# Splitting the last block's output stage between GpSimd and Vector, with filler matmuls in the last block and a reordered recurrence product

A Trainium2 kernel in raw Bass, reviewed for correctness before it was run.

## The reference

~~~python
import numpy as np
import jax
import jax.numpy as jnp
def _softmax(x, axis=-1):
    return jax.nn.softmax(x, axis=axis)
def _gelu(x):
    return jax.nn.gelu(x, approximate=True)
def _silu(x):
    return jax.nn.silu(x)
def _sigmoid(x):
    return jax.nn.sigmoid(x)
def _layernorm(x, axis=-1, eps=1e-05):
    m = jnp.mean(x, axis=axis, keepdims=True)
    v = jnp.var(x, axis=axis, keepdims=True)
    return (x - m) / jnp.sqrt(v + eps)
def _scatter_add(tgt, idx, src, axis=0):
    return tgt.at[idx].add(src)
def _segment_sum(src, seg, n):
    return jax.ops.segment_sum(src, seg, n)
kernel_name = 'mk_cond_resid_d2_seqx_r4_9b525d'
def setup_inputs(seed: int=0):
    np.random.seed(seed)
    _w = jnp.asarray
    def _rec_inputs():
        import jax
        import jax.numpy as jnp
        _rk = jax.random.key(seed)
        x = -0.000125 + 0.9999 * jax.random.normal(jax.random.fold_in(_rk, 1), (8, 256, 256), jnp.float32)
        _lenS = 256 - jax.random.randint(jax.random.fold_in(_rk, 7), (8,), 0, max(1, 256 // 4) + 1, jnp.int32)
        _lenS2 = 256 - jax.random.randint(jax.random.fold_in(_rk, 8), (8,), 0, max(1, 256 // 4) + 1, jnp.int32)
        cond_1024 = -0.00493535 + 1.00056 * jax.random.normal(jax.random.fold_in(_rk, 11), (8, 256), jnp.float32)
        return (x, cond_1024)
    x, cond_1024 = _rec_inputs()
    def _L0_cond_setup():
        import jax, jax.numpy as jnp
        import numpy as np
        def _lstm(x, h0, Wx, Wh, b):
            H = h0.shape[1]
            xW = jnp.einsum('ntd,dk->ntk', x, Wx) + b
            c0 = jnp.zeros_like(h0)
            def step(carry, xw_t):
                prev_h, prev_c = carry
                a = xw_t + prev_h @ Wh
                i = jax.nn.sigmoid(a[:, :H])
                f = jax.nn.sigmoid(a[:, H:2 * H])
                o = jax.nn.sigmoid(a[:, 2 * H:3 * H])
                g = jnp.tanh(a[:, 3 * H:])
                next_c = f * prev_c + i * g
                next_h = o * jnp.tanh(next_c)
                return ((next_h, next_c), next_h)
            _, hs = jax.lax.scan(step, (h0, c0), jnp.swapaxes(xW, 0, 1))
            return jnp.swapaxes(hs, 0, 1)
        key = jax.random.key(seed)
        k_x, k_h0, k_wx, k_wh = jax.random.split(key, 4)
        N, T, D, H = (64, 128, 256, 256)
        x = jax.random.normal(k_x, (N, T, D), dtype=jnp.float32)
        h0 = jax.random.normal(k_h0, (N, H), dtype=jnp.float32)
        Wx = jax.random.normal(k_wx, (D, 4 * H), dtype=jnp.float32) / jnp.sqrt(jnp.float32(D))
        Wh = jax.random.normal(k_wh, (H, 4 * H), dtype=jnp.float32) / jnp.sqrt(jnp.float32(H))
        b = jnp.zeros((4 * H,), dtype=jnp.float32)
        return {'x': x, 'h0': h0, 'Wx': Wx, 'Wh': Wh, 'b': b}
    _L0_cond_all = _L0_cond_setup()
    _L0_cond_in = {k: v for k, v in _L0_cond_all.items() if k in ('Wx', 'Wh', 'b')}
    del _L0_cond_all
    def _L1_cond_setup():
        import jax, jax.numpy as jnp
        import numpy as np
        IN_FEATURES = 256
        OUT_FEATURES = 256
        BATCH = 32
        SEQ = 256
        EPS = 1e-08
        key = jax.random.key(seed)
        k1, k2, k3 = jax.random.split(key, 3)
        Efou = jax.random.normal(k1, (BATCH, SEQ, IN_FEATURES), dtype=jnp.float32)
        y = jax.random.normal(k2, (BATCH, IN_FEATURES), dtype=jnp.float32)
        weight = jax.random.normal(k3, (IN_FEATURES, OUT_FEATURES), dtype=jnp.float32)
        return {'Efou': Efou, 'y': y, 'weight': weight}
    _L1_cond_all = _L1_cond_setup()
    _L1_cond_in = {k: v for k, v in _L1_cond_all.items() if k in ('weight',)}
    del _L1_cond_all
    return {'x': x, 'cond_1024': cond_1024, 'L0_cond_Wx': _L0_cond_in['Wx'], 'L0_cond_Wh': _L0_cond_in['Wh'], 'L0_cond_b': _L0_cond_in['b'], 'L1_cond_weight': _L1_cond_in['weight']}
def reference(x, cond_1024, L0_cond_Wx, L0_cond_Wh, L0_cond_b, L1_cond_weight):
    import jax
    import jax.numpy as jnp
    def _L0_cond_ref(x, h0, Wx, Wh, b):
        import jax, jax.numpy as jnp
        import numpy as np
        def _lstm(x, h0, Wx, Wh, b):
            H = h0.shape[1]
            xW = jnp.einsum('ntd,dk->ntk', x, Wx) + b
            c0 = jnp.zeros_like(h0)
            def step(carry, xw_t):
                prev_h, prev_c = carry
                a = xw_t + prev_h @ Wh
                i = jax.nn.sigmoid(a[:, :H])
                f = jax.nn.sigmoid(a[:, H:2 * H])
                o = jax.nn.sigmoid(a[:, 2 * H:3 * H])
                g = jnp.tanh(a[:, 3 * H:])
                next_c = f * prev_c + i * g
                next_h = o * jnp.tanh(next_c)
                return ((next_h, next_c), next_h)
            _, hs = jax.lax.scan(step, (h0, c0), jnp.swapaxes(xW, 0, 1))
            return jnp.swapaxes(hs, 0, 1)
        return _lstm(x, h0, Wx, Wh, b)
    def _L1_cond_ref(Efou, y, weight):
        import jax, jax.numpy as jnp
        import numpy as np
        IN_FEATURES = 256
        OUT_FEATURES = 256
        BATCH = 32
        SEQ = 256
        EPS = 1e-08
        scale = 1.0 / np.sqrt(np.float32(weight.shape[0]))
        ys = y * scale
        d = jax.lax.rsqrt(jnp.einsum('bi,io->bo', ys * ys, weight * weight) + EPS)
        out = jnp.einsum('bsi,io->bso', Efou * ys[:, None, :], weight) * d[:, None, :]
        return out
    x = x + _L0_cond_ref(x, cond_1024, L0_cond_Wx, L0_cond_Wh, L0_cond_b)
    x = x + _L1_cond_ref(x, cond_1024, L1_cond_weight)
    return x
_drawn_inputs = setup_inputs
def setup_inputs(seed=0):
    import zlib
    import numpy as np
    out = dict(_drawn_inputs(seed))
    spreads = {'L0_cond_b': (0.0, 0.1)}
    factors = {}
    for name, (base, spread) in spreads.items():
        noise = np.random.default_rng([zlib.crc32(name.encode()), seed]).standard_normal(out[name].shape)
        drawn = base * np.exp(spread * noise) if base else spread * noise
        out[name] = jnp.asarray(drawn.astype(out[name].dtype))
    for name, factor in factors.items():
        out[name] = (out[name] * factor).astype(out[name].dtype)
    return out
~~~

## The kernel before

This version passed the check below.

~~~python
import concourse.bass as bass
from concourse import mybir
from contextlib import ExitStack
F32 = mybir.dt.float32
F16 = mybir.dt.float16
BF16 = mybir.dt.bfloat16
I32 = mybir.dt.int32
ALU = mybir.AluOpType
ACT = mybir.ActivationFunctionType
AX = mybir.AxisListType
P = 128
BT = 16
GATES = 4
EPS = 1e-8
WIN = 4
L0 = 2
NEWTON = 4
WU = (7, 1)
def lstm_modulated_residual(
    nc: bass.Bass,
    x: bass.AP,
    cond: bass.AP,
    Wx: bass.AP,
    Wh: bass.AP,
    b: bass.AP,
    W1: bass.AP,
    out: bass.AP,
):
    N, T, D = x.shape
    HID = D
    KC = D // P
    NB = T // BT
    G4 = GATES * HID
    assert N * BT == P and D == 2 * P and NB % 2 == 0 and NB >= 6
    HALVES = range(KC)
    IFO = 3 * HID
    ctx = ExitStack()
    with ctx:
        def sb(name, shape, dt=F32):
            return ctx.enter_context(nc.sbuf_tensor(name, shape, dt))
        def pb(name, shape, dt=F32):
            return ctx.enter_context(nc.psum_tensor(name, shape, dt))
        def sem(name):
            return ctx.enter_context(nc.semaphore(name))
        wx_sb = sb("wx_sb", [P, KC, G4])
        wh_sb = sb("wh_sb", [P, KC, G4])
        wh_hi = sb("wh_hi", [P, KC, G4], F16)
        wh_lo = sb("wh_lo", [P, KC, G4], F16)
        w1_sb = sb("w1_sb", [P, KC, D])
        w1_sq = sb("w1_sq", [P, KC, D])
        QUAD = 32
        ROWS = GATES * KC
        bias_rows = sb("bias_rows", [3 * QUAD, P])
        bias_rest = sb("bias_rest", [3 * QUAD, P])
        bias_parts = sb("bias_parts", [3 * QUAD, P], BF16)
        bias_sel = sb("bias_sel", [3 * QUAD, ROWS, P], BF16)
        warm = sb("warm", [P, 512], BF16)
        ident = sb("ident", [P, P])
        row_max = sb("row_max", [P, KC])
        all_max = sb("all_max", [P, KC])
        top = sb("top", [P, 1])
        max_pow2 = sb("max_pow2", [P, 1])
        scale_w = sb("scale_w", [P, 1])
        scale_ifo = sb("scale_ifo", [P, 1])
        scale_g = sb("scale_g", [P, 1])
        unscale = sb("unscale", [P, 1])
        cond_sb = sb("cond_sb", [N, D])
        h0T = sb("h0T", [P, 2, KC, BT, N])
        first_gates = sb("first_gates", [P, KC, GATES, N])
        h0_gates = sb("h0_gates", [P, KC, GATES, N])
        ys = sb("ys", [P, KC, N])
        ys_sq = sb("ys_sq", [P, KC, N])
        ys_rep = sb("ys_rep", [P, KC, BT, N])
        ys_sq_rep = sb("ys_sq_rep", [P, KC, BT, N])
        sq_sum = sb("sq_sum", [P, D])
        half_sum = sb("half_sum", [P, D])
        demod = sb("demod", [P, D])
        demod_sq = sb("demod_sq", [P, D])
        x_in = sb("x_in", [P, 2, D])
        XT = sb("XT", [P, 2, KC, BT, N])
        H_all = sb("H_all", [P, 2, KC, BT, N])
        XR = sb("XR", [P, KC, P])
        R = sb("R", [P, KC, P])
        Z = sb("Z", [P, KC, P])
        y_sb = sb("y_sb", [P, D])
        r_sb = sb("r_sb", [P, D])
        yd_sb = sb("yd_sb", [P, D])
        o_sb = sb("o_sb", [P, 2, D])
        tg = [[sb(f"tg{q}{h}", [P, 4, N]) for h in HALVES] for q in range(2)]
        to = [sb(f"to{q}", [P, KC, N]) for q in range(2)]
        uv = [[sb(f"uv{q}{h}", [P, 2, N]) for h in HALVES] for q in range(2)]
        tc = [[sb(f"tc{q}{h}", [P, N]) for h in HALVES] for q in range(2)]
        H_hi = [sb(f"H_hi{h}", [P, WIN, WIN, N], F16) for h in HALVES]
        H_lo = [sb(f"H_lo{h}", [P, WIN, WIN, N], F16) for h in HALVES]
        ifg_ps = [[pb(f"ifg_ps{q}{h}", [P, 4, BT, N]) for h in HALVES] for q in range(2)]
        o_ps = [pb(f"o_ps{q}", [P, 2 * KC, BT, N]) for q in range(2)]
        turn_ps = pb("turn_ps", [P, 512])
        xT_ps = turn_ps[:, 0:KC * P]
        r_ps = turn_ps[:, KC * P:2 * KC * P]
        y_ps = pb("y_ps", [P, 512])
        condT_ps = y_ps[:, 0:KC * N].rearrange("p (k s) -> p k s", k=KC)
        h0_ps = ifg_ps[1]
        x_loaded = [sem(f"x_loaded{q}") for q in range(2)]
        wx_loaded = sem("wx_loaded")
        wh_loaded = [sem(f"wh_loaded{k}") for k in range(KC)]
        b_loaded = sem("b_loaded")
        w1_loaded = sem("w1_loaded")
        cond_loaded = sem("cond_loaded")
        out_stored = [sem(f"out_stored{q}") for q in range(2)]
        warm_set = sem("warm_set")
        bias_cleared = sem("bias_cleared")
        sel_zero = sem("sel_zero")
        sel_ready = sem("sel_ready")
        ident_zero = sem("ident_zero")
        ident_ready = sem("ident_ready")
        prep = sem("prep")
        max_ready = sem("max_ready")
        allmax_ready = sem("allmax_ready")
        unscale_ready = sem("unscale_ready")
        condT_ready = sem("condT_ready")
        ys_ready = sem("ys_ready")
        h0_cleared = sem("h0_cleared")
        h0_ready = sem("h0_ready")
        h0_summed = sem("h0_summed")
        h0_scaled = sem("h0_scaled")
        first_summed = sem("first_summed")
        wx_scaled = [sem(f"wx_scaled{k}") for k in range(KC)]
        bias_ready = sem("bias_ready")
        scale_ready = sem("scale_ready")
        hi_ready = sem("hi_ready")
        split_ready = sem("split_ready")
        c0_ready = sem("c0_ready")
        ysq_ready = sem("ysq_ready")
        norm_in = sem("norm_in")
        norm_sums = sem("norm_sums")
        sums_copied = sem("sums_copied")
        pool_prep = sem("pool_prep")
        gates_ready = [sem(f"gates_ready{h}") for h in HALVES]
        tg_ready = [sem(f"tg_ready{h}") for h in HALVES]
        o_summed = sem("o_summed")
        uv_ready = [sem(f"uv_ready{h}") for h in HALVES]
        c_ready = [sem(f"c_ready{h}") for h in HALVES]
        tc_ready = [sem(f"tc_ready{h}") for h in HALVES]
        hi_made = [sem(f"hi_made{h}") for h in HALVES]
        full_made = [sem(f"full_made{h}") for h in HALVES]
        lo_made = [sem(f"lo_made{h}") for h in HALVES]
        x_turned = sem("x_turned")
        XT_ready = sem("XT_ready")
        XR_ready = sem("XR_ready")
        R_ready = sem("R_ready")
        Z_ready = sem("Z_ready")
        l1_ready = sem("l1_ready")
        l1_copied = sem("l1_copied")
        yd_ready = sem("yd_ready")
        o_ready = sem("o_ready")
        x_rows = x.rearrange("s t d -> t s d")
        out_rows = out.rearrange("s t d -> t s d")
        w_view = "(k p) n -> p k n"
        XW_CHUNKS = GATES * 3
        block = ctx.enter_context(nc.Block())
        @block.sync
        def _(sp):
            def load_x(n, q):
                sp.dma_start(x_in[:, q, :], x_rows[bass.ds(n * BT, BT)]).then_inc(x_loaded[q], 16)
            def block_io(n, q, first=False, ahead=2):
                if ahead >= 2:
                    sp.wait_ge(x_turned, n + 1)
                    load_x(n + 2, q)
                if not first:
                    sp.wait_ge(o_ready, n)
                    sp.dma_start(out_rows[bass.ds((n - 1) * BT, BT)], o_sb[:, 1 - q, :]).then_inc(out_stored[1 - q], 16)
            for k in range(KC):
                sp.dma_start(wh_sb[:, k, :], Wh[k * P:(k + 1) * P, :]).then_inc(wh_loaded[k], 16)
            sp.wait_ge(bias_cleared, 1)
            for i in range(3):
                sp.dma_start(bias_rows[QUAD * i:QUAD * i + ROWS, :], b.rearrange("(r n) -> r n", n=P)).then_inc(b_loaded, 16)
            sp.dma_start(wx_sb[:], Wx.rearrange(w_view, p=P)).then_inc(wx_loaded, 16)
            load_x(1, 1)
            block_io(0, 0, first=True)
            block_io(1, 1)
            with sp.Fori(1, NB // 2 - 1) as j:
                block_io(2 * j, 0)
                block_io(2 * j + 1, 1)
            block_io(NB - 2, 0, ahead=1)
            block_io(NB - 1, 1, ahead=0)
            sp.wait_ge(o_ready, NB)
            sp.dma_start(out_rows[(NB - 1) * BT:], o_sb[:, 1, :]).then_inc(out_stored[1], 16)
            for q in range(2):
                sp.wait_ge(out_stored[q], 16 * NB // 2)
        @block.scalar
        def _(act):
            act.dma_start(cond_sb[:], cond).then_inc(cond_loaded, 16)
            act.dma_start(x_in[:, 0, :], x_rows[0:BT]).then_inc(x_loaded[0], 16)
            act.dma_start(w1_sb[:], W1.rearrange(w_view, p=P)).then_inc(w1_loaded, 16)
            def copy_xT(n, q, piece):
                w = KC * P // 4
                flat = XT[:, q].rearrange("p k t s -> p (k t s)")
                ins = nc.scalar.mul(flat[:, piece * w:(piece + 1) * w], xT_ps[:, piece * w:(piece + 1) * w], 2.0)
                if piece == 3:
                    ins.then_inc(XT_ready, 1)
            def copy_l1(piece):
                w = D // 4
                at = slice(piece % 4 * w, (piece % 4 + 1) * w)
                if piece < 4:
                    nc.scalar.copy(y_sb[:, at], y_ps[:, at])
                else:
                    ins = nc.scalar.mul(r_sb[:, at], r_ps[:, at], 0.5)
                    if piece == 7:
                        ins.then_inc(l1_copied, 1)
            def side(n, q, s, first=False, ahead=2):
                if first and s == 1:
                    act.wait_ge(norm_sums, 1)
                    nc.scalar.copy(sq_sum[:], y_ps[:, 0:D]).then_inc(sums_copied, 1)
                if not first and 7 <= s < 11:
                    if s == 7:
                        if not isinstance(n, int) or n > 1:
                            act.wait_ge(o_ready, n - 1)
                        act.wait_ge(l1_ready, n)
                    copy_l1(2 * (s - 7))
                    copy_l1(2 * (s - 7) + 1)
                if ahead >= 2 and 12 <= s < 14:
                    if s == 12:
                        act.wait_ge(XR_ready, n + 1)
                        act.wait_ge(x_turned, n + 3)
                    copy_xT(n + 2, q, 2 * (s - 12))
                    copy_xT(n + 2, q, 2 * (s - 12) + 1)
            def steps(n, q, **edge):
                for s in range(BT):
                    r = s % 2
                    very_first = edge.get("first") and s == 0
                    for h in HALVES:
                        act.wait_ge(gates_ready[h], n * BT + s + 1)
                        gates = first_gates[:, h, 0:3] if very_first else ifg_ps[q][h][:, 0:3, s, :]
                        nc.scalar.activation(tg[r][h][:, 0:3, :], gates, ACT.Tanh,
                                             scale=unscale_reg).then_inc(tg_ready[h], 1)
                    act.wait_ge(o_summed, n * BT + s + 1)
                    gates = first_gates[:, :, 3] if very_first else o_ps[q][:, 0:KC, s, :]
                    nc.scalar.activation(to[r][:], gates, ACT.Tanh,
                                         scale=unscale_reg)
                    for h in HALVES:
                        act.wait_ge(c_ready[h], n * BT + s + 1)
                        nc.scalar.activation(tc[r][h][:], tg[1 - r][h][:, 3, :], ACT.Tanh,
                                             scale=0.5).then_inc(tc_ready[h], 1)
                    side(n, q, s, **edge)
            def first_x(n):
                act.wait_ge(x_turned, n + 1)
                for piece in range(4):
                    copy_xT(n, n, piece)
            first_x(0)
            act.wait_ge(wx_loaded, 16)
            act.wait_ge(scale_ready, 1)
            nc.scalar.mul(wx_sb[:, 0, 0:IFO], wx_sb[:, 0, 0:IFO], scale_ifo[:]).then_inc(wx_scaled[0], 1)
            nc.scalar.mul(wx_sb[:, 0, IFO:G4], wx_sb[:, 0, IFO:G4], scale_g[:]).then_inc(wx_scaled[0], 1)
            first_x(1)
            unscale_reg = ctx.enter_context(act.register("unscale_reg"))
            nc.scalar.reg_load(unscale_reg, unscale[0:1, 0:1].bitcast(I32))
            steps(0, 0, first=True)
            steps(1, 1)
            with act.Fori(1, NB // 2 - 1) as j:
                steps(2 * j, 0)
                steps(2 * j + 1, 1)
            steps(NB - 2, 0, ahead=1)
            steps(NB - 1, 1, ahead=0)
        @block.vector
        def _(dve):
            count = [0]
            def done(ins):
                count[0] += 1
                ins.then_inc(prep, 1)
                dve.wait_ge(prep, count[0])
            nc.vector.memset(warm[:], 0.0).then_inc(warm_set, 1)
            nc.vector.memset(bias_rows[:], 0.0).then_inc(bias_cleared, 1)
            nc.vector.memset(h0T[:].rearrange("p v k t s -> p (v k t s)"), 0.0).then_inc(h0_cleared, 1)
            for h in HALVES:
                nc.vector.memset(tg[0][h][:, 3, :], 0.0).then_inc(c0_ready, 1)
                for part in (H_hi, H_lo):
                    nc.vector.memset(part[h][:].rearrange("p w t s -> p (w t s)").bitcast(I32), 0).then_inc(c0_ready, 1)
            dve.wait_ge(condT_ready, 1)
            nc.vector.tensor_scalar(ys[:], condT_ps, float(D) ** -0.5, None, ALU.mult).then_inc(ys_ready, 1)
            dve.wait_ge(h0_cleared, 1)
            for v, factor in enumerate((0.5, 1.0)):
                nc.vector.tensor_scalar(h0T[:, v, :, 0, :], condT_ps, factor, None, ALU.mult).then_inc(h0_ready, 1)
            for k in range(KC):
                dve.wait_ge(wh_loaded[k], 16)
                nc.vector.tensor_reduce(row_max[:, k:k + 1], wh_sb[:, k, :], AX.X, ALU.max,
                                        apply_absolute_value=True).then_inc(max_ready, 1)
            dve.wait_ge(allmax_ready, 1)
            done(nc.vector.tensor_reduce(top[:], all_max[:], AX.X, ALU.max))
            done(nc.vector.tensor_scalar(max_pow2[:].bitcast(I32), top[:].bitcast(I32), 0x7F800000, None, ALU.bitwise_and))
            done(nc.vector.tensor_scalar(unscale[:], max_pow2[:], 2.0 ** -30, 2.0 ** -14, ALU.max, ALU.mult))
            done(nc.vector.reciprocal(scale_w[:], unscale[:]))
            nc.vector.tensor_scalar(scale_ifo[:], scale_w[:], 0.25, None, ALU.mult)
            nc.vector.tensor_scalar(scale_g[:], scale_w[:], 0.5, None, ALU.mult).then_inc(scale_ready, 1)
            dve.wait_ge(scale_ready, 1)
            for cols, scale in ((slice(0, IFO), scale_ifo), (slice(IFO, G4), scale_g)):
                ins = nc.vector.tensor_scalar(wh_hi[:, :, cols], wh_sb[:, :, cols], scale[:], None, ALU.mult)
                ins.then_inc(hi_ready, 1)
            dve.wait_ge(wx_loaded, 16)
            nc.vector.tensor_scalar(wx_sb[:, 1, 0:IFO], wx_sb[:, 1, 0:IFO], scale_ifo[:], None, ALU.mult).then_inc(wx_scaled[1], 1)
            nc.vector.tensor_scalar(wx_sb[:, 1, IFO:G4], wx_sb[:, 1, IFO:G4], scale_g[:], None, ALU.mult).then_inc(wx_scaled[1], 1)
            dve.wait_ge(h0_summed, 1)
            for h in HALVES:
                nc.vector.tensor_scalar(h0_gates[:, h], h0_ps[h][:, :, 0, :], scale_w[:], None, ALU.mult).then_inc(h0_scaled, 1)
            dve.wait_ge(hi_ready, 2)
            for cols, scale in ((slice(0, IFO), scale_ifo), (slice(IFO, G4), scale_g)):
                nc.vector.scalar_tensor_tensor(out=wh_lo[:, :, cols], in0=wh_sb[:, :, cols], scalar=scale[:],
                                               in1=wh_hi[:, :, cols], op0=ALU.mult,
                                               op1=ALU.subtract).then_inc(split_ready, 1)
            dve.wait_ge(h0_scaled, 2)
            for h in HALVES:
                dve.wait_ge(first_summed, h + 1)
                nc.vector.tensor_tensor(first_gates[:, h, 0:3], h0_gates[:, h, 0:3], ifg_ps[0][h][:, 0:3, 0, :],
                                        ALU.add).then_inc(gates_ready[h], 1)
            dve.wait_ge(first_summed, 3)
            nc.vector.tensor_tensor(first_gates[:, :, 3], h0_gates[:, :, 3], o_ps[0][:, 0:KC, 0, :],
                                    ALU.add).then_inc(o_summed, 1)
            def cell(n, h, s):
                r = s % 2
                dve.wait_ge(tg_ready[h], n * BT + s + 1)
                nc.vector.scalar_tensor_tensor(out=uv[r][h][:], in0=tg[r][h][:, 0:2, :], scalar=1.0,
                                               in1=tg[r][h][:, 2:4, :], op0=ALU.add,
                                               op1=ALU.mult).then_inc(uv_ready[h], 1)
                dve.wait_ge(uv_ready[h], n * BT + s + 1)
                nc.vector.scalar_tensor_tensor(out=tg[1 - r][h][:, 3, :], in0=uv[r][h][:, 1, :], scalar=0.5,
                                               in1=uv[r][h][:, 0, :], op0=ALU.mult,
                                               op1=ALU.add).then_inc(c_ready[h], 1)
            def hidden_hi(n, h, s):
                r = s % 2
                dve.wait_ge(tc_ready[h], n * BT + s + 1)
                w = (s + 1) % WIN
                nc.vector.scalar_tensor_tensor(out=H_hi[h][:, w, w, :], in0=to[r][:, h, :], scalar=1.0, in1=tc[r][h][:],
                                               op0=ALU.add, op1=ALU.mult).then_inc(hi_made[h], 1)
            def hidden(n, q, h, s):
                r = s % 2
                nc.vector.scalar_tensor_tensor(out=H_all[:, q, h, s, :], in0=to[r][:, h, :], scalar=1.0, in1=tc[r][h][:],
                                               op0=ALU.add, op1=ALU.mult).then_inc(full_made[h], 1)
            def hidden_lo(n, q, h, s):
                w = (s + 1) % WIN
                dve.wait_ge(full_made[h], n * BT + s + 1)
                nc.vector.tensor_tensor(H_lo[h][:, w, w, :], H_all[:, q, h, s, :], H_hi[h][:, w, w, :],
                                        ALU.subtract).then_inc(lo_made[h], 1)
            def steps(n, q, first=False):
                for s in range(BT):
                    for h in HALVES:
                        cell(n, h, s)
                    if s == 0 and not first and not (isinstance(n, int) and n < 2):
                        dve.wait_ge(R_ready, n - 1)
                    hidden_hi(n, 0, s)
                    hidden(n, q, 0, s)
                    hidden_hi(n, 1, s)
                    hidden(n, q, 1, s)
                    hidden_lo(n, q, 0, s)
                    hidden_lo(n, q, 1, s)
            dve.wait_ge(c0_ready, 3 * KC)
            steps(0, 0, first=True)
            steps(1, 1)
            with dve.Fori(1, NB // 2 - 1) as j:
                steps(2 * j, 0)
                steps(2 * j + 1, 1)
            steps(NB - 2, 0)
            steps(NB - 1, 1)
            dve.wait_ge(XR_ready, NB)
            dve.wait_ge(l1_ready, NB - 1)
            for h in HALVES:
                dve.wait_ge(full_made[h], NB * BT)
            flat = "p k t s -> p (k t s)"
            Rf = R[:].rearrange("p k m -> p (k m)")
            nc.vector.tensor_tensor(Rf, H_all[:, 1].rearrange(flat), XR[:].rearrange("p k m -> p (k m)"),
                                    ALU.add).then_inc(R_ready, 1)
            dve.wait_ge(R_ready, NB)
            nc.vector.tensor_tensor(Z[:].rearrange("p k m -> p (k m)"), Rf, ys_rep[:].rearrange(flat),
                                    ALU.mult).then_inc(Z_ready, 1)
            dve.wait_ge(o_ready, NB - 1)
            dve.wait_ge(out_stored[1], 8 * (NB - 2))
            dve.wait_ge(l1_ready, NB)
            nc.vector.tensor_tensor(yd_sb[:], y_ps[:, 0:D], demod[:], ALU.mult).then_inc(yd_ready, 1)
            dve.wait_ge(yd_ready, NB)
            nc.vector.scalar_tensor_tensor(out=o_sb[:, 1, :], in0=r_ps, scalar=0.5, in1=yd_sb[:], op0=ALU.mult,
                                           op1=ALU.add).then_inc(o_ready, 1)
        @block.gpsimd
        def _(pool):
            nc.gpsimd.memset(ident[:], 0.0).then_inc(ident_zero, 1)
            pool.wait_ge(ident_zero, 1)
            nc.gpsimd.affine_select(out=ident[:], in_=ident[:], compare_op=ALU.not_equal, fill=1.0, base=0,
                                    pattern=[[-1, P]], channel_multiplier=1).then_inc(ident_ready, 1)
            nc.gpsimd.memset(bias_sel[:], 0.0).then_inc(sel_zero, 1)
            pool.wait_ge(sel_zero, 1)
            for g, (rows, factor) in enumerate((((0, 3 * KC), 0.5), ((3 * KC, ROWS), 1.0))):
                for i in range(3):
                    if i > 0:
                        pool.wait_ge(sel_ready, 3 * g + i)
                    part = bias_sel[:, rows[0]:rows[1], :]
                    nc.gpsimd.affine_select(out=part, in_=part, compare_op=ALU.not_equal, fill=factor,
                                            base=-QUAD * i - rows[0], pattern=[[-1, rows[1] - rows[0]], [0, P]],
                                            channel_multiplier=1).then_inc(sel_ready, 1)
            pool.wait_ge(max_ready, KC)
            nc.gpsimd.partition_all_reduce(all_max[:], row_max[:], P, bass.bass_isa.ReduceOp.max).then_inc(allmax_ready, 1)
            count = [0]
            def done(ins):
                count[0] += 1
                ins.then_inc(pool_prep, 1)
                pool.wait_ge(pool_prep, count[0])
            pool.wait_ge(b_loaded, 48)
            done(nc.gpsimd.tensor_copy(bias_parts[:], bias_rows[:]))
            done(nc.gpsimd.tensor_tensor(bias_rest[:], bias_rows[:], bias_parts[:], ALU.subtract))
            second, third = slice(QUAD, 2 * QUAD), slice(2 * QUAD, 3 * QUAD)
            nc.gpsimd.tensor_copy(bias_parts[second, :], bias_rest[second, :])
            done(nc.gpsimd.tensor_copy(bias_parts[third, :], bias_rest[third, :]))
            done(nc.gpsimd.tensor_tensor(bias_rest[third, :], bias_rest[third, :], bias_parts[third, :], ALU.subtract))
            done(nc.gpsimd.tensor_copy(bias_parts[third, :], bias_rest[third, :]))
            pool.wait_ge(scale_ready, 1)
            nc.gpsimd.tensor_scalar(bias_parts[:], bias_parts[:], scale_w[0:3 * QUAD, :], None, ALU.mult).then_inc(bias_ready, 1)
            pool.wait_ge(ys_ready, 1)
            done(nc.gpsimd.tensor_tensor(ys_sq[:], ys[:], ys[:], ALU.mult))
            for k in range(KC):
                nc.gpsimd.tensor_copy(ys_sq_rep[:, k], ys_sq[:, k:k + 1, :].to_broadcast([P, BT, N])).then_inc(norm_in, 1)
            pool.wait_ge(w1_loaded, 16)
            nc.gpsimd.tensor_tensor(w1_sq[:], w1_sb[:], w1_sb[:], ALU.mult).then_inc(norm_in, 1)
            for k in range(KC):
                nc.gpsimd.tensor_scalar(ys_rep[:, k], ys[:, k:k + 1, :].to_broadcast([P, BT, N]), 0.5, None,
                                        ALU.mult).then_inc(ysq_ready, 1)
            def modulate(n, q):
                pool.wait_ge(XT_ready, n + 2)
                for h in HALVES:
                    pool.wait_ge(full_made[h], (n + 1) * BT)
                if not isinstance(n, int) or n > 0:
                    pool.wait_ge(l1_ready, n)
                flat = "p k t s -> p (k t s)"
                Rf = R[:].rearrange("p k m -> p (k m)")
                pool.wait_ge(XR_ready, n + 1)
                nc.gpsimd.tensor_tensor(Rf, H_all[:, q].rearrange(flat), XR[:].rearrange("p k m -> p (k m)"),
                                        ALU.add).then_inc(R_ready, 1)
                pool.wait_ge(R_ready, n + 1)
                nc.gpsimd.tensor_tensor(Z[:].rearrange("p k m -> p (k m)"), Rf, ys_rep[:].rearrange(flat),
                                        ALU.mult).then_inc(Z_ready, 1)
                keep_x(1 - q)
            def keep_x(q):
                nc.gpsimd.tensor_copy(XR[:].rearrange("p k m -> p (k m)"),
                                      XT[:, q].rearrange("p k t s -> p (k t s)")).then_inc(XR_ready, 1)
            def finish(n, q):
                pool.wait_ge(l1_copied, n + 1)
                nc.gpsimd.tensor_tensor(yd_sb[:], y_sb[:], demod[:], ALU.mult).then_inc(yd_ready, 1)
                pool.wait_ge(yd_ready, n + 1)
                if not isinstance(n, int) or n > 1:
                    pool.wait_ge(out_stored[q], 8 * (n - q))
                nc.gpsimd.tensor_tensor(o_sb[:, q, :], yd_sb[:], r_sb[:], ALU.add).then_inc(o_ready, 1)
            pool.wait_ge(XT_ready, 1)
            keep_x(0)
            pool.wait_ge(ysq_ready, 2)
            pool.wait_ge(sums_copied, 1)
            done(nc.gpsimd.tensor_scalar(sq_sum[:], sq_sum[:], EPS, None, ALU.add))
            nc.gpsimd.tensor_scalar(half_sum[:], sq_sum[:], 0.5, None, ALU.mult)
            done(nc.gpsimd.tensor_scalar(demod[:].bitcast(I32), sq_sum[:].bitcast(I32), -0.5, float(0x5F3759DF), ALU.mult, ALU.add))
            for _ in range(NEWTON):
                done(nc.gpsimd.tensor_tensor(demod_sq[:], demod[:], demod[:], ALU.mult))
                done(nc.gpsimd.tensor_tensor(demod_sq[:], demod_sq[:], half_sum[:], ALU.mult))
                done(nc.gpsimd.tensor_scalar(demod_sq[:], demod_sq[:], -1.0, 1.5, ALU.mult, ALU.add))
                done(nc.gpsimd.tensor_tensor(demod[:], demod[:], demod_sq[:], ALU.mult))
            for n in range(2):
                modulate(n, n)
                finish(n, n)
            with pool.Fori(1, NB // 2 - 1) as j:
                for q in range(2):
                    modulate(2 * j + q, q)
                    finish(2 * j + q, q)
            modulate(NB - 2, 0)
            finish(NB - 2, 0)
        @block.tensor
        def _(pe):
            def turn_x(n, q):
                pe.wait_ge(x_loaded[q], 8 * (n - q) + 16)
                for k in range(KC):
                    ins = nc.tensor.transpose(xT_ps[:, k * P:(k + 1) * P], x_in[:, q, k * P:(k + 1) * P], ident[:])
                ins.then_inc(x_turned, 1)
            def gate_at(q, h, gate):
                col = (0, 1, 3, 2)[gate] * HID + h * P
                to = ifg_ps[q][h][:, gate] if gate < 3 else o_ps[q][:, h]
                return to, slice(col, col + P)
            def opens_bank(h, gate):
                return gate == 0 or (gate == 3 and h == 0)
            def gates_from_x(q, piece):
                h, rest = divmod(piece, GATES * KC)
                gate, k = divmod(rest, KC)
                to, cols = gate_at(q, h, gate)
                return nc.tensor.matmul(to.rearrange("p t s -> p (t s)"), wx_sb[:, k, cols],
                                 XT[:, q, k].rearrange("p t s -> p (t s)"),
                                 start=k == 0 and opens_bank(h, gate), stop=True,
                                 skip_group_check=True)
            def gates_from_bias(q, piece):
                h, gate = divmod(piece, GATES)
                to, _ = gate_at(q, h, gate)
                row = (0, 1, 3, 2)[gate] * KC + h
                return nc.tensor.matmul(to.rearrange("p t s -> p (t s)"), bias_parts[:], bias_sel[:, row, :],
                                 start=False, stop=True, skip_group_check=True)
            def l1_product(k, half):
                cols = slice(half * P, (half + 1) * P)
                nc.tensor.matmul(y_ps[:, cols], Z[:, k], w1_sb[:, k, cols], start=(k == 0), stop=(k == KC - 1))
            def l1_turn():
                for k in range(KC):
                    ins = nc.tensor.transpose(r_ps[:, k * P:(k + 1) * P], R[:, k], ident[:])
                ins.then_inc(l1_ready, 1)
            XP = KC * GATES * KC
            def side(n, q, s, first=False, ahead=2):
                if ahead >= 1:
                    if s == 0:
                        pe.wait_ge(XT_ready, n + 2)
                    gates_from_x(1 - q, s)
                    if s >= BT // 2:
                        gates_from_bias(1 - q, s - BT // 2)
                if ahead >= 2 and s == 11:
                    if not first:
                        pe.wait_ge(l1_copied, n)
                    turn_x(n + 2, q)
                if not first:
                    if s == L0:
                        pe.wait_ge(Z_ready, n)
                    if L0 <= s < L0 + 4:
                        l1_product((s - L0) % 2, (s - L0) // 2)
                    if s == L0 + 4:
                        l1_turn()
            def recurrence(n, q, s):
                t = n * BT + s
                window = slice(s - s % WIN, s - s % WIN + WIN)
                def products(k, h, part, w, gates=range(3)):
                    for gate in gates:
                        to, cols = gate_at(q, h, gate)
                        ins = nc.tensor.matmul(to[:, window, :], w[:, k, cols], part[k][:, s % WIN],
                                               start=False, stop=True, skip_group_check=True)
                    return ins
                def hi_products(k, h):
                    products(k, h, H_hi, wh_hi)
                    products(k, h, H_hi, wh_lo)
                pe.wait_ge(hi_made[0], t)
                hi_products(0, 0)
                pe.wait_ge(tg_ready[1], t)
                hi_products(0, 1)
                pe.wait_ge(hi_made[1], t)
                hi_products(1, 0)
                pe.wait_ge(lo_made[0], t)
                products(0, 0, H_lo, wh_hi)
                pe.wait_ge(lo_made[1], t)
                products(1, 0, H_lo, wh_hi).then_inc(gates_ready[0], 1)
                products(0, 1, H_lo, wh_hi)
                hi_products(1, 1)
                products(1, 1, H_lo, wh_hi).then_inc(gates_ready[1], 1)
                for k in range(KC):
                    for part, w in ((H_hi, wh_hi), (H_hi, wh_lo), (H_lo, wh_hi)):
                        for h in HALVES:
                            ins = products(k, h, part, w, [3])
                ins.then_inc(o_summed, 1)
            def steps(n, q, **edge):
                for s in range(BT):
                    if s == 1 and edge.get("first"):
                        pe.wait_ge(split_ready, 2)
                    if s > 0 or not edge.get("first"):
                        recurrence(n, q, s)
                    side(n, q, s, **edge)
            def from_h0(h, gate, k):
                _, cols = gate_at(0, h, gate)
                return nc.tensor.matmul(h0_ps[h][:, gate].rearrange("p t s -> p (t s)"), wh_sb[:, k, cols],
                                        h0T[:, gate == 2, k].rearrange("p t s -> p (t s)"),
                                        start=(k == 0 and gate == 0), stop=True, skip_group_check=True)
            def warm_up(times):
                for _ in range(times):
                    nc.tensor.matmul(o_ps[1].rearrange("p a t s -> p (a t s)")[:], warm[:, 0:P], warm[:], start=True, stop=True)
            pe.wait_ge(warm_set, 1)
            warm_up(WU[0])
            pe.wait_ge(ident_ready, 1)
            pe.wait_ge(cond_loaded, 16)
            for k in range(KC):
                ins = nc.tensor.transpose(y_ps[:, k * N:(k + 1) * N], cond_sb[:, k * P:(k + 1) * P], ident[0:N, 0:N])
            ins.then_inc(condT_ready, 1)
            warm_up(WU[1])
            pe.wait_ge(h0_ready, 2)
            for k in range(KC):
                pe.wait_ge(wh_loaded[k], 16)
                for h in HALVES:
                    for gate in range(GATES):
                        ins = from_h0(h, gate, k)
                    if k == KC - 1 and h == KC - 1:
                        ins.then_inc(h0_summed, 1)
                if k == 0:
                    turn_x(0, 0)
            pe.wait_ge(XT_ready, 1)
            turn_x(1, 1)
            for gate in range(GATES):
                pe.wait_ge(wx_scaled[0], 2 if gate == 2 else 1)
                for h in HALVES:
                    gates_from_x(0, (GATES * h + gate) * KC)
            pe.wait_ge(wx_scaled[1], 2)
            pe.wait_ge(sel_ready, 6)
            pe.wait_ge(bias_ready, 1)
            for gates in ([(0, 0), (0, 1), (0, 2)], [(1, 0), (1, 1), (1, 2)], [(0, 3), (1, 3)]):
                for h, gate in gates:
                    gates_from_x(0, (GATES * h + gate) * KC + 1)
                for h, gate in gates:
                    ins = gates_from_bias(0, GATES * h + gate)
                ins.then_inc(first_summed, 1)
            pe.wait_ge(norm_in, 3)
            for k in range(KC):
                ins = nc.tensor.matmul(y_ps[:, 0:D], ys_sq_rep[:, k].rearrange("p t s -> p (t s)"), w1_sq[:, k],
                                       start=(k == 0), stop=(k == KC - 1))
            ins.then_inc(norm_sums, 1)
            pe.wait_ge(h0_scaled, 2)
            steps(0, 0, first=True)
            steps(1, 1)
            with pe.Fori(1, NB // 2 - 1) as j:
                steps(2 * j, 0)
                steps(2 * j + 1, 1)
            steps(NB - 2, 0, ahead=1)
            steps(NB - 1, 1, ahead=0)
            pe.wait_ge(Z_ready, NB)
            pe.wait_ge(l1_copied, NB - 1)
            for half in range(2):
                for k in range(KC):
                    l1_product(k, half)
            l1_turn()
_INS = ['x', 'cond_1024', 'L0_cond_Wx', 'L0_cond_Wh', 'L0_cond_b', 'L1_cond_weight']
_OUTS = [((8, 256, 256), 'float32')]
def kernel(**inputs):
    import numpy as _np
    import concourse.bacc as _bacc
    from concourse import mybir as _mybir
    from concourse.bass_utils import run_bass_kernel_spmd as _run
    nc = _bacc.Bacc("TRN2", target_bir_lowering=False, num_devices=1)
    arrays, args = {}, []
    for name in _INS:
        a = _np.ascontiguousarray(inputs[name])
        arrays[f"in_{name}_dram"] = a
        args.append(nc.dram_tensor(f"in_{name}_dram", a.shape, _mybir.dt.from_np(a.dtype), kind="ExternalInput").ap())
    for i, (shape, dtype) in enumerate(_OUTS):
        dt = _mybir.dt.from_np(_np.dtype(dtype))
        args.append(nc.dram_tensor(f"out_{i}_dram", shape, dt, kind="ExternalOutput").ap())
    lstm_modulated_residual(nc, *args)
    r = _run(nc, [arrays], core_ids=[0])
    got = tuple(r.results[0][f"out_{i}_dram"] for i in range(len(_OUTS)))
    return got[0]
~~~

## The change

The change shortens the serial tail after the last LSTM step. GpSimd forms R and Z for the first twelve steps of the last block while the recurrence is still running, so Vector handles only the last four steps. The final projection is written as two halves in two PSUM banks, letting Vector drain one while the tensor engine fills the other. Filler matmuls into the idle `o_ps[0]` keep the tensor engine clocked up, and one low-part product moves ahead of the `lo_made[1]` wait to fill a gap.

~~~diff
--- before.py
+++ after.py
@@ -13,8 +13,9 @@
 GATES = 4
 EPS = 1e-8
 WIN = 4
 L0 = 2
+LATE = 12
 NEWTON = 4
 WU = (7, 1)
 def lstm_modulated_residual(
     nc: bass.Bass,
@@ -152,8 +153,17 @@
         l1_ready = sem("l1_ready")
         l1_copied = sem("l1_copied")
         yd_ready = sem("yd_ready")
         o_ready = sem("o_ready")
+        RZ_early = sem("RZ_early")
+        R_late = sem("R_late")
+        Z_late = sem("Z_late")
+        y_late = sem("y_late")
+        yd_late = sem("yd_late")
+        o_late = sem("o_late")
+        y_late_ps = [y_ps[:, 0:P], ifg_ps[0][0][:, 0].rearrange("p t s -> p (t s)")]
+        def by_step(rows):
+            return rows[:].rearrange("p k (t s) -> p k t s", s=N)
         x_rows = x.rearrange("s t d -> t s d")
         out_rows = out.rearrange("s t d -> t s d")
         w_view = "(k p) n -> p k n"
         XW_CHUNKS = GATES * 3
@@ -182,9 +192,9 @@
                 block_io(2 * j, 0)
                 block_io(2 * j + 1, 1)
             block_io(NB - 2, 0, ahead=1)
             block_io(NB - 1, 1, ahead=0)
-            sp.wait_ge(o_ready, NB)
+            sp.wait_ge(o_late, 2)
             sp.dma_start(out_rows[(NB - 1) * BT:], o_sb[:, 1, :]).then_inc(out_stored[1], 16)
             for q in range(2):
                 sp.wait_ge(out_stored[q], 16 * NB // 2)
         @block.scalar
@@ -338,46 +348,52 @@
                 w = (s + 1) % WIN
                 dve.wait_ge(full_made[h], n * BT + s + 1)
                 nc.vector.tensor_tensor(H_lo[h][:, w, w, :], H_all[:, q, h, s, :], H_hi[h][:, w, w, :],
                                         ALU.subtract).then_inc(lo_made[h], 1)
-            def steps(n, q, first=False):
+            def steps(n, q):
                 for s in range(BT):
                     for h in HALVES:
                         cell(n, h, s)
-                    if s == 0 and not first and not (isinstance(n, int) and n < 2):
-                        dve.wait_ge(R_ready, n - 1)
+                    if isinstance(n, int) and n == NB - 1 and s == BT - 1:
+                        dve.wait_ge(RZ_early, 2)
+                        for h in HALVES:
+                            dve.wait_ge(tc_ready[h], NB * BT)
+                            hidden(n, q, h, s)
+                        continue
                     hidden_hi(n, 0, s)
                     hidden(n, q, 0, s)
                     hidden_hi(n, 1, s)
                     hidden(n, q, 1, s)
                     hidden_lo(n, q, 0, s)
                     hidden_lo(n, q, 1, s)
+                if not isinstance(n, int) or 0 < n < NB - 1:
+                    dve.wait_ge(R_ready, n)
             dve.wait_ge(c0_ready, 3 * KC)
-            steps(0, 0, first=True)
+            steps(0, 0)
             steps(1, 1)
             with dve.Fori(1, NB // 2 - 1) as j:
                 steps(2 * j, 0)
                 steps(2 * j + 1, 1)
             steps(NB - 2, 0)
             steps(NB - 1, 1)
-            dve.wait_ge(XR_ready, NB)
-            dve.wait_ge(l1_ready, NB - 1)
             for h in HALVES:
                 dve.wait_ge(full_made[h], NB * BT)
-            flat = "p k t s -> p (k t s)"
-            Rf = R[:].rearrange("p k m -> p (k m)")
-            nc.vector.tensor_tensor(Rf, H_all[:, 1].rearrange(flat), XR[:].rearrange("p k m -> p (k m)"),
-                                    ALU.add).then_inc(R_ready, 1)
-            dve.wait_ge(R_ready, NB)
-            nc.vector.tensor_tensor(Z[:].rearrange("p k m -> p (k m)"), Rf, ys_rep[:].rearrange(flat),
-                                    ALU.mult).then_inc(Z_ready, 1)
+            late = slice(LATE, BT)
+            nc.vector.tensor_tensor(by_step(R)[:, :, late], H_all[:, 1, :, late], by_step(XR)[:, :, late],
+                                    ALU.add).then_inc(R_late, 1)
+            dve.wait_ge(R_late, 1)
+            nc.vector.tensor_tensor(by_step(Z)[:, :, late], by_step(R)[:, :, late], ys_rep[:, :, late],
+                                    ALU.mult).then_inc(Z_late, 1)
             dve.wait_ge(o_ready, NB - 1)
             dve.wait_ge(out_stored[1], 8 * (NB - 2))
-            dve.wait_ge(l1_ready, NB)
-            nc.vector.tensor_tensor(yd_sb[:], y_ps[:, 0:D], demod[:], ALU.mult).then_inc(yd_ready, 1)
-            dve.wait_ge(yd_ready, NB)
-            nc.vector.scalar_tensor_tensor(out=o_sb[:, 1, :], in0=r_ps, scalar=0.5, in1=yd_sb[:], op0=ALU.mult,
-                                           op1=ALU.add).then_inc(o_ready, 1)
+            columns = [slice(half * P, (half + 1) * P) for half in range(2)]
+            for half, cols in enumerate(columns):
+                dve.wait_ge(y_late, half + 1)
+                nc.vector.tensor_tensor(yd_sb[:, cols], y_late_ps[half], demod[:, cols], ALU.mult).then_inc(yd_late, 1)
+            for half, cols in enumerate(columns):
+                dve.wait_ge(yd_late, half + 1)
+                nc.vector.scalar_tensor_tensor(out=o_sb[:, 1, cols], in0=r_ps[:, cols], scalar=0.5, in1=yd_sb[:, cols],
+                                               op0=ALU.mult, op1=ALU.add).then_inc(o_late, 1)
         @block.gpsimd
         def _(pool):
             nc.gpsimd.memset(ident[:], 0.0).then_inc(ident_zero, 1)
             pool.wait_ge(ident_zero, 1)
@@ -464,8 +480,18 @@
                     modulate(2 * j + q, q)
                     finish(2 * j + q, q)
             modulate(NB - 2, 0)
             finish(NB - 2, 0)
+            early = slice(0, LATE)
+            for h in HALVES:
+                pool.wait_ge(full_made[h], (NB - 1) * BT + LATE)
+            pool.wait_ge(l1_ready, NB - 1)
+            pool.wait_ge(XR_ready, NB)
+            nc.gpsimd.tensor_tensor(by_step(R)[:, :, early], H_all[:, 1, :, early], by_step(XR)[:, :, early],
+                                    ALU.add).then_inc(RZ_early, 1)
+            pool.wait_ge(RZ_early, 1)
+            nc.gpsimd.tensor_tensor(by_step(Z)[:, :, early], by_step(R)[:, :, early], ys_rep[:, :, early],
+                                    ALU.mult).then_inc(RZ_early, 1)
         @block.tensor
         def _(pe):
             def turn_x(n, q):
                 pe.wait_ge(x_loaded[q], 8 * (n - q) + 16)
@@ -500,8 +526,10 @@
                     ins = nc.tensor.transpose(r_ps[:, k * P:(k + 1) * P], R[:, k], ident[:])
                 ins.then_inc(l1_ready, 1)
             XP = KC * GATES * KC
             def side(n, q, s, first=False, ahead=2):
+                if ahead == 0:
+                    warm_up(1, o_ps[0])
                 if ahead >= 1:
                     if s == 0:
                         pe.wait_ge(XT_ready, n + 2)
                     gates_from_x(1 - q, s)
@@ -537,11 +565,12 @@
                 pe.wait_ge(hi_made[1], t)
                 hi_products(1, 0)
                 pe.wait_ge(lo_made[0], t)
                 products(0, 0, H_lo, wh_hi)
+                products(0, 1, H_lo, wh_hi, [0])
                 pe.wait_ge(lo_made[1], t)
                 products(1, 0, H_lo, wh_hi).then_inc(gates_ready[0], 1)
-                products(0, 1, H_lo, wh_hi)
+                products(0, 1, H_lo, wh_hi, [1, 2])
                 hi_products(1, 1)
                 products(1, 1, H_lo, wh_hi).then_inc(gates_ready[1], 1)
                 for k in range(KC):
                     for part, w in ((H_hi, wh_hi), (H_hi, wh_lo), (H_lo, wh_hi)):
@@ -559,19 +588,19 @@
                 _, cols = gate_at(0, h, gate)
                 return nc.tensor.matmul(h0_ps[h][:, gate].rearrange("p t s -> p (t s)"), wh_sb[:, k, cols],
                                         h0T[:, gate == 2, k].rearrange("p t s -> p (t s)"),
                                         start=(k == 0 and gate == 0), stop=True, skip_group_check=True)
-            def warm_up(times):
+            def warm_up(times, bank):
                 for _ in range(times):
-                    nc.tensor.matmul(o_ps[1].rearrange("p a t s -> p (a t s)")[:], warm[:, 0:P], warm[:], start=True, stop=True)
+                    nc.tensor.matmul(bank[:].rearrange("p a t s -> p (a t s)"), warm[:, 0:P], warm[:], start=True, stop=True)
             pe.wait_ge(warm_set, 1)
-            warm_up(WU[0])
+            warm_up(WU[0], o_ps[1])
             pe.wait_ge(ident_ready, 1)
             pe.wait_ge(cond_loaded, 16)
             for k in range(KC):
                 ins = nc.tensor.transpose(y_ps[:, k * N:(k + 1) * N], cond_sb[:, k * P:(k + 1) * P], ident[0:N, 0:N])
             ins.then_inc(condT_ready, 1)
-            warm_up(WU[1])
+            warm_up(WU[1], o_ps[1])
             pe.wait_ge(h0_ready, 2)
             for k in range(KC):
                 pe.wait_ge(wh_loaded[k], 16)
                 for h in HALVES:
@@ -608,14 +637,20 @@
                 steps(2 * j, 0)
                 steps(2 * j + 1, 1)
             steps(NB - 2, 0, ahead=1)
             steps(NB - 1, 1, ahead=0)
-            pe.wait_ge(Z_ready, NB)
+            warm_up(2, o_ps[0])
+            pe.wait_ge(RZ_early, 2)
             pe.wait_ge(l1_copied, NB - 1)
+            pe.wait_ge(R_late, 1)
+            for k in range(KC):
+                nc.tensor.transpose(r_ps[:, k * P:(k + 1) * P], R[:, k], ident[:])
+            pe.wait_ge(Z_late, 1)
             for half in range(2):
                 for k in range(KC):
-                    l1_product(k, half)
-            l1_turn()
+                    ins = nc.tensor.matmul(y_late_ps[half], Z[:, k], w1_sb[:, k, half * P:(half + 1) * P],
+                                           start=(k == 0), stop=(k == KC - 1))
+                ins.then_inc(y_late, 1)
 _INS = ['x', 'cond_1024', 'L0_cond_Wx', 'L0_cond_Wh', 'L0_cond_b', 'L1_cond_weight']
 _OUTS = [((8, 256, 256), 'float32')]
 def kernel(**inputs):
     import numpy as _np
~~~

## The check

The check is the build for the chip, then a run in the instruction-level simulator with its race detector on. The run must end, and the outputs must be finite and agree with the reference within bounds. The ways it can end:

A. it passes
B. a data race: two accesses to the same memory (SBUF, PSUM or DRAM) that nothing orders, a PSUM bank conflict among them
C. a semaphore race: a wait that different increments can meet, or an increment or clear that is not ordered with a wait and can change what the wait sees
D. deadlock or hang: instructions wait on each other for ever, whether the build finds the cycle, the simulator stops, or the run times out
E. NaN or inf turns up in an output or on the way
F. wrong values: finite, but they differ from the reference by more than the check allows
G. a read of memory that was never written or still holds another tile's data, or an access out of bounds
H. the build refuses the kernel: no space, an operand or instruction that the hardware rules do not allow, or a check of the builder such as low-precision accumulation
I. the chip stops the program with an error

## The review, before the run

Sizes: NB = 16, BT = 16, KC = 2. The last block is n = 15 with q = 1.

**R and Z, split writers (highest risk).**
- GpSimd writes steps 0–11 and Vector writes steps 12–15, so together they cover all 16.
- Before writing, GpSimd waits `l1_ready` ≥ 15. PE raises the 15th at block 15, s = 6, after the `l1_product` reads of Z and on the last transpose of R, so the old contents have been consumed.
- `XR_ready` ≥ 16 is reachable: one `keep_x(0)` plus fifteen from `modulate(0..14)`.
- `full_made[h]` ≥ 15·16+12 = 252 means steps 0–11 are written.
- Vector no longer waits on `XR_ready` or `l1_ready` itself. It waits `RZ_early` ≥ 2 at s = 15, and GpSimd raises that only after both of those waits, so the order carries through.
- PE waits `RZ_early` 2 and `R_late` 1 before the transposes, then `Z_late` 1 before the products.

**H_all.**
- GpSimd reads `H_all[:, 1, :, early]` while Vector may be writing steps 12–14. The bytes are disjoint, but the strided read spans h = 0, steps 12–15, in its outer range.
- The passing version already had this pattern. `first_gates[:, :, 3]` is written with no order against ACT's read of `first_gates[:, 1, 0:3]`. An extent-only detector should have objected there.
- The reuse wait moved from the start of block n (`R_ready` ≥ n−1) to the end of block n (`R_ready` ≥ n) for n = 1..14. It protects the same blocks 2..15. `modulate(n-1)` needs nothing from block n+1, so no cycle arises.

**Last step without `hidden_hi`/`hidden_lo`.** PE's largest waits on `hi_made` and `lo_made` are 255, and both counters reach 255 at s = 14. `hidden` still raises `full_made` to 256. `tc_ready` ≥ 256 also covers `to`, because ACT runs in order.

**Deadlock at `dve.wait_ge(RZ_early, 2)`.**
- GpSimd first runs `finish(14)`, which needs `l1_copied` 15 (ACT, s = 10 of block 15).
- It also needs `out_stored[0]` ≥ 112, the seven stores of blocks 0..12.
- Neither depends on Vector's last step. Both `cell` calls precede the wait, so ACT can proceed.

**Retired counts.** `R_ready`, `Z_ready`, `l1_ready`, `yd_ready` and `o_ready` now end at 15. Every wait for 16 on them is gone, and SP waits `o_late` 2 instead. The final `out_stored` waits of 128 are still met.

**PSUM.**
- `warm_up(1, o_ps[0])` runs only in block 15, which uses `o_ps[1]` and makes no `gates_from_x` for a next block. ACT's last read of `o_ps[0]` (t = 239) precedes `tc_ready` 240, then `hi_made[0]` 240, which PE waits on before the first filler matmul.
- `ifg_ps[0][0]` was last read at t = 239 and is covered by the same chain. Its new group uses `start=(k == 0)`, which clears old written-bits. No other group is open there.
- Vector reads half 0 from the `y_ps` bank while PE writes half 1 into the `ifg_ps[0][0]` bank, so the banks differ. The `r_ps` transposes come before both products in PE order, so `y_late` covers them. `l1_copied` 15 frees `y_ps` and `turn_ps` from ACT.

**Reordered product.** `products(0, 1, H_lo, wh_hi, [0])` follows both `tg_ready[1]` ≥ t and `lo_made[0]` ≥ t. The later call takes gates `[1, 2]`, so nothing is dropped or doubled. Accumulation order per element is unchanged.

**Output buffers.** `yd_sb` is protected by `o_ready` 15 and `o_sb[:, 1]` by `out_stored[1]` ≥ 112. `yd_late` and `y_late` each come from one in-order engine.

**Shapes and operands.** `by_step` gives [128, 2, 12, 8] and [128, 2, 4, 8], three free dimensions. That fits the 3-D patterns the Trainium skill's "DVE: scalar operands, raw-bit mode, write accounting and state across instructions" page gives for tensor-tensor. Each Vector instruction has at most one PSUM input. PSUM stays at eight banks, and 71 semaphores are in use.

**Numerics.** The same operations and factors are used, with 0.5 on `r_ps` and 0.5 inside `ys_rep`.

The least trusted place is the concurrent strided read of `H_all`, followed by the group bookkeeping of the new matmuls issued without `skip_group_check`.

A 0.90, B 0.04, C 0.01, D 0.01, E 0.005, F 0.01, G 0.005, H 0.015, I 0.005

Forecast: A

## The result

The version passed the check.

## An earlier try

An earlier version of this change failed with a data race:

~~~text
RaceCondition: Single-core race (core 0)
READ(XR) without proper synchronization with prior op WRITE(XR) which is Pool instruction #123, but this READ is only synchronized with Pool instructions through #122.
Prior Instruction I-3315 :  PL TensorCopy out=[dt.float32@XR_set:[[256, 128], [1, 256]]] in=[dt.float32@XT_set+256:[[512, 128], [1, 256]]]  update:S[XR_ready]++1
Current Instruction I-3123 : DVE TensorTensor wait:S[full_made1]>=256 out=[dt.float32@R_set+96:[[256, 128], [128, 2], [1, 32]]] in=[dt.float32@H_all_set+352:[[512, 128], [128, 2], [1, 32]], dt.float32@XR_set+96:[[256, 128], [128, 2], [1, 32]]] op=AluOpType.add  update:S[R_late]++1
~~~

From that version to this one:

~~~diff
--- before.py
+++ after.py
@@ -354,6 +354,7 @@
                     for h in HALVES:
                         cell(n, h, s)
                     if isinstance(n, int) and n == NB - 1 and s == BT - 1:
+                        dve.wait_ge(RZ_early, 2)
                         for h in HALVES:
                             dve.wait_ge(tc_ready[h], NB * BT)
                             hidden(n, q, h, s)
@@ -384,10 +385,11 @@
                                     ALU.mult).then_inc(Z_late, 1)
             dve.wait_ge(o_ready, NB - 1)
             dve.wait_ge(out_stored[1], 8 * (NB - 2))
-            for half in range(2):
-                cols = slice(half * P, (half + 1) * P)
+            columns = [slice(half * P, (half + 1) * P) for half in range(2)]
+            for half, cols in enumerate(columns):
                 dve.wait_ge(y_late, half + 1)
                 nc.vector.tensor_tensor(yd_sb[:, cols], y_late_ps[half], demod[:, cols], ALU.mult).then_inc(yd_late, 1)
+            for half, cols in enumerate(columns):
                 dve.wait_ge(yd_late, half + 1)
                 nc.vector.scalar_tensor_tensor(out=o_sb[:, 1, cols], in0=r_ps[:, cols], scalar=0.5, in1=yd_sb[:, cols],
                                                op0=ALU.mult, op1=ALU.add).then_inc(o_late, 1)
~~~

## Which parts matter

Each of these was run through the same check:

- the change without its part at lines 362 to 468 (from `dve.wait_ge(XR_ready, NB)`) of the kernel before: deadlocked ("DeadlockException: Deadlock detected! / simulate(): machine quiescent with 5 timeline(s) still parked — deadlock: /   core 0 I-120: parked on SemWait { wait: SyncWait { sync_type: semaphore, id: 170, ant_name: Some("o_late"), wait_mode: sem_ge_imm, wait_value: Some(2), wait_reg: None }, receive_overhead_ns: 0 }")

## Why

The riskiest place is the split of R and Z between two engines, and the earlier try decides what it depends on. In the kernel before, Vector's tail opened with `dve.wait_ge(XR_ready, NB)`. The change drops that line and puts a wait for `XR_ready` ≥ 16 on GpSimd, yet Vector still reads XR for steps 12 to 15. The failing version was stopped at that read: "READ(XR) without proper synchronization with prior op WRITE(XR) which is Pool instruction #123, but this READ is only synchronized with Pool instructions through #122."

Code order fits that message. In `modulate`, the Z multiply comes directly before `keep_x`. PE waits `Z_ready` ≥ 15 at s = 2 of block 15, and that reaches Vector through the gates. So Vector was ordered behind `modulate(14)`'s multiply and not behind the copy that follows it.

The repair is `dve.wait_ge(RZ_early, 2)` in the last step. GpSimd raises `RZ_early` only after `pool.wait_ge(XR_ready, NB)`. `XR_ready` reaches 16 from one `keep_x(0)` and fifteen calls of `modulate`. The copy, GpSimd's early add and Vector's late add are therefore ordered in that sequence. The step between versions also regroups the output loop into two loops. No run separates that from the added wait, but only the wait touches the reported pair.

That wait must not close a cycle. GpSimd's two increments need `finish(14)`, `l1_ready` 15, `full_made` ≥ 252 and `XR_ready` 16. All come from steps earlier than the point where Vector waits, and both `cell` calls precede it. The passing run agrees.

The run without the part from old line 362 to 468 shows that the new waits hang without the code that raises their signals. By the printed line range, that removal takes out Vector's new tail and GpSimd's early work, while Vector's wait in its last step, PE's waits and SP's `sp.wait_ge(o_late, 2)` stay. In code order, Vector reaches its `RZ_early` wait first and the increments it needs are absent. SP's wait could not be met in any case, since `o_late` is raised only in Vector's new tail. The tool prints only SP's wait on `o_late`. The other four of the "5 timeline(s) still parked" are not shown.

The reuse of `H_all` is kept. The old wait was `R_ready` ≥ n−1 inside block n. The new one is `R_ready` ≥ n at the end of block n, for n = 1 to 14. Each protects a half of `H_all` from being overwritten before `modulate` has read it. PE's wait `Z_ready` ≥ n at s = 2 of block n, which reaches Vector through the gates, comes after the same read, so by the code leaving out one of these waits need not expose a block (not run).

GpSimd's early read of `H_all` and Vector's writes of steps 12 to 14 have no order between them. They touch disjoint bytes: the tool prints the late part as offset 352, which is 256 + 12·8, with pattern `[128, 2], [1, 32]`. The check accepted the pair. A `LATE` above the 12 in the `full_made` wait would break this, but both use the same name.

PSUM holds by disuse and by bank. Block 15 uses `o_ps[1]`, so `warm_up(1, o_ps[0])` overwrites a finished bank. The second half-product goes to `ifg_ps[0][0]`, idle since block 14, so Vector can read `y_ps` while PE fills it. Putting both halves in `y_ps` would let a PE write and a Vector read share a bank (not run).

The evidence does not settle whether the filler matmuls, the moved `[0]` product or the regrouped output loop matter, since none was removed alone.

## On a chip

The pass leaves open whether the change gains any time: the filler matmuls aim at the clock gate that the Trainium skill's "TensorE: Matmul & The Clock Gate" page describes, and no timing is shown. It also leaves open real overlap in PSUM, though by the code Vector's read of the first half and PE's write of the second lie in different banks. No chip run is shown.

## The review in hindsight

The forecast was right. The deciding step was the one on the removed waits: "Vector no longer waits on `XR_ready` or `l1_ready` itself. It waits `RZ_early` ≥ 2 at s = 15, and GpSimd raises that only after both of those waits, so the order carries through." The earlier try failed at exactly this edge, with that wait missing, so the review closed the right suspicion with the right line.

The deadlock argument for the same wait also holds: it put both `cell` calls before the wait and traced `finish(14)` back to earlier steps.

The review marked the split of R and Z, which holds this edge, as the highest risk. At the end it gave least trust to the strided read of `H_all`, where the bytes are disjoint and a similar interleaving in `first_gates` had already passed; the check reported nothing there. For `l1_ready`, Vector is also ordered through PE's own program order and the gates, so XR was the only one of the two that needed the new wait.

## What to carry to other kernels

When part of a stage moves to another engine and a wait moves with it, list every operand the old engine still reads or writes and find the wait that covers each one. A chain that reaches the producer's previous instruction does not cover the next: the earlier try was ordered through Pool #122 and raced with #123. Where a wait on a later signal of the same producer stands in for the removed one, check that the signal is the increment of a later compute instruction of that engine, as `RZ_early` is here and as `tc_ready` is for `to`, or that the producer itself waits for the write's completion before it raises that signal, as GpSimd also does here with `pool.wait_ge(XR_ready, NB)`. Once the final signal is renamed, producers and waiters must change together, as the deadlock with one part left out shows.
